# A change to a kernel

A Trainium2 kernel in Tile. Each change is traced through the code before it is run; then its result is given, and at the end why.

## The inputs

From the reference program:

~~~python
kernel_name = 'mk_cond_resid_d2_seqx_r2_c85c95'
~~~

The reference program's inputs, by name, type and shape:

~~~text
x: float32 [8, 512, 512]
cond_1024: float32 [8, 512]
L0_cond_base_layer: float32 [512, 512]
L0_cond_w1: float32 [512, 512]
L0_cond_b1: float32 [512]
L0_cond_w2: float32 [512, 8192]
L0_cond_b2: float32 [8192]
L0_cond_ln_g: float32 [512]
L0_cond_ln_b: float32 [512]
L1_cond_router_W: float32 [1024, 8]
L1_cond_router_bias: float32 [8]
L1_cond_w1: float32 [512, 1024]
L1_cond_w3: float32 [512, 1024]
L1_cond_w2: float32 [1024, 512]
L1_cond_W1e: float32 [8, 512, 512]
L1_cond_W2e: float32 [8, 512, 512]
~~~

## The kernel

This version passes the check below.

~~~python
from contextlib import ExitStack
import concourse.bass as bass
import concourse.tile as tile
from concourse import mybir
from concourse.masks import make_identity
from concourse._compat import with_exitstack
F32 = mybir.dt.float32
F16 = mybir.dt.float16
I32 = mybir.dt.int32
U32 = mybir.dt.uint32
AF = mybir.ActivationFunctionType
ALU = mybir.AluOpType
AX = mybir.AxisListType
P = 128
D = 512
NB = 8
NT = 32
NE = 8
HS = 1024
RANK = 8
NSLOT = 71
NFULL = 64
WHERE = 8
AHEAD = 1
PIECES = (1, 3, 4)
LATE = (2, 10)
ASIDE0 = (1, 3)
NST = 5
PRE = (0, 5, 3, 4, 1)
POST = (2, 6, 7)
LN_EPS = 1e-5
SX = 16.0
SBASE = 16.0
SXA = 64.0
SH = 64.0
SW = 1024.0
SZ = 4.0
SG = 0.25
PASSES = ((0, 0), (0, 1), (1, 0))
@with_exitstack
def cond_resid_kernel(
    ctx: ExitStack,
    tc: tile.TileContext,
    x: bass.AP,
    cond: bass.AP,
    base_layer: bass.AP,
    c_w1: bass.AP,
    c_b1: bass.AP,
    c_w2: bass.AP,
    c_b2: bass.AP,
    ln_g: bass.AP,
    ln_b: bass.AP,
    router_W: bass.AP,
    router_bias: bass.AP,
    s_w1: bass.AP,
    s_w3: bass.AP,
    s_w2: bass.AP,
    W1e: bass.AP,
    W2e: bass.AP,
    out: bass.AP,
):
    nc = tc.nc
    PSUM = bass.MemoryType.PSUM
    xf = x.flatten_outer_dims()
    cst = ctx.enter_context(tc.tile_pool(name="cst", bufs=1, side="left"))
    big = ctx.enter_context(tc.tile_pool(name="big", bufs=1, side="left"))
    dram = ctx.enter_context(tc.tile_pool(name="dram", bufs=1, space=bass.MemoryType.DRAM))
    ps = ctx.enter_context(tc.tile_pool(name="ps", bufs=1, space=PSUM))
    x2d = dram.tile([NT * P, 2 * D], F16, name="x2d")
    bd = dram.tile([NB * 4 * P, D], F32, name="bd")
    yd = dram.tile([NSLOT * P, D], F32, name="yd")
    def bank(tag, bufs, name, shape=(P, 512), dtype=F32):
        return ps.tile(list(shape), dtype, tag=tag, bufs=bufs, name=name)
    def split(hi, lo, src, scale):
        last = split_hi(hi, src, scale)
        split_lo(hi, lo, src, scale)
        return last
    def split_hi(hi, src, scale):
        return nc.scalar.activation(hi, src, AF.Copy, scale=scale)
    def split_lo(hi, lo, src, scale):
        nc.vector.scalar_tensor_tensor(lo, src, scale, hi, op0=ALU.mult, op1=ALU.subtract)
    def split_aside(hi, lo, src, scale):
        nc.scalar.activation(src, src, AF.Copy, scale=scale)
        nc.scalar.activation(hi, src, AF.Copy)
        nc.gpsimd.tensor_tensor(lo, src, hi, op=ALU.subtract)
    identF = cst.tile([P, P], F32, name="identF")
    make_identity(nc, identF)
    bias8 = cst.tile([P, NE], F32, name="bias8")
    s_all = cst.tile([P, NT, NE], F32, name="s_all")
    r16 = cst.tile([P, 4, 16], F16, name="r16")
    tb = cst.tile([P, NB, NE], F32, name="tb")
    sl = cst.tile([P, 2, NT], U32, name="sl")
    gate = cst.tile([P, 2, NT], F32, name="gate")
    ids = cst.tile([P, NSLOT], U32, name="ids")
    eidx = cst.tile([1, NSLOT + 1], I32, name="eidx")
    xt = big.tile([P, NB, 4, 2, 4, P], F16, name="xt")
    ws1 = big.tile([P, 2, 4, HS], F16, name="ws1")
    ws3 = big.tile([P, 2, 4, HS], F16, name="ws3")
    ws2 = big.tile([P, 2, 8, D], F16, name="ws2")
    wk = ctx.enter_context(tc.tile_pool(name="wk", bufs=1, side="left", reuse_waits="tile"))
    w2e = xt.rearrange("p e t h c m -> p e (t h c m)").rearrange("p e (h c o) -> p e h c o", h=2, c=4)
    room = [w[:, h].rearrange("p c n -> p (c n)")[:, k * 2048 : (k + 1) * 2048] for w in (ws1, ws3) for h in range(2) for k in range(2)]
    w2st, w2hl = room[:NST], [v.rearrange("p (h w) -> p h w", h=2) for v in room[NST:]]
    w2st = [v.bitcast(F32) for v in w2st]
    ws2v = ws2.rearrange("p a f o -> p (a f o)")
    y0a = ws2v[:, 4096:8192].bitcast(F32).rearrange("p (t o) -> p t o", t=4)
    def transposed(dst, src):
        return nc.sync.dma_start_transpose(dst, src)
    def stile(tag, bufs, name, shape=(P, D), dtype=F32):
        return wk.tile(list(shape), dtype, tag=tag, bufs=bufs, name=name)
    def shared_blocks(blocks):
        prev = None
        def second(lo, hi):
            b, f, a, py, _ = prev
            for t in range(lo, hi):
                for i, (ha, hw) in enumerate(PASSES):
                    nc.tensor.matmul(
                        py[t],
                        a[:, ha, t * P : (t + 1) * P],
                        ws2[:, hw, f, :],
                        start=(f == 0 and i == 0),
                        stop=(f == 7 and i == 2),
                    )
        def finished():
            b, f, _, py, finish = prev
            if f == 7:
                for t in range(4):
                    finish(b, t, py[t])
        py = None
        for b, xsrc, finish in blocks:
            for f in range(8):
                pp = []
                for i, w in enumerate((ws1, ws3)):
                    pp.append(bank(("p1", "p3")[i], 1, f"pp{b}_{f}_{i}"))
                    n = 0
                    for c in range(4):
                        for hw, hx in PASSES:
                            nc.tensor.matmul(
                                pp[i],
                                w[:, hw, c, f * P : (f + 1) * P],
                                xsrc[:, :, hx, c, :],
                                start=(n == 0),
                                stop=(n == 11),
                            )
                            n += 1
                    if i == 0:
                        s = stile("s", 2, f"s{b}_{f}")
                        mark["act"] = nc.scalar.activation(s, pp[0], AF.Silu, scale=1.0 / SW)
                    yield b, f, i
                mark["dve"] = nc.vector.tensor_tensor(s, pp[1], s, op=ALU.mult)
                a = stile("aT", 2, f"a{b}_{f}", (P, 2, D), F16)
                split(a[:, 0, :], a[:, 1, :], s, SG / SW)
                if prev is not None:
                    second(0, 2)
                    yield b, f, 2
                    second(2, 4)
                    finished()
                    yield b, f, 3
                if f == 0:
                    py = [bank("py", 4, f"py{b}_{t}") for t in range(4)]
                prev = (b, f, a, py, finish)
        yield None
        second(0, 4)
        finished()
    mark = {}
    KS = 1.0 / (SG * SW * 3.0)
    spot = cst.tile([P, 1], F32, name="spot")
    def warm_table(func, after=None):
        with tc.issue_after(after.ins) if after is not None else ExitStack():
            nc.scalar.activation(spot, identF[:, 0:1], func)
    rest = {}
    def preload(b, t):
        if t < 4 and b != PRE[-1]:
            rest[b, t] = wtile("xg", 3, f"rest{b}_{t}", (P, 2 * D), F16)
            r0 = b * 512 + t * P
            nc.sync.dma_start(rest[b, t], x2d[r0 : r0 + P, :])
    def finish_pre(b, t, py):
        r0 = b * 512 + t * P
        acc = stile("fx", 3, f"facc{b}_{t}")
        if b == PRE[-1]:
            if t % 2:
                nc.scalar.activation(acc, py, AF.Copy, scale=KS)
            else:
                nc.vector.tensor_scalar_mul(acc, py, KS)
        else:
            xh = rest.pop((b, t))
            nc.vector.scalar_tensor_tensor(acc, py, KS, xh[:, 0:D], op0=ALU.mult, op1=ALU.add)
            nc.vector.tensor_tensor(acc, acc, xh[:, D : 2 * D], op=ALU.add)
            preload(b, t + 3)
        nc.sync.dma_start(bd[r0 : r0 + P, :], acc)
    with ExitStack() as c12:
        p12 = c12.enter_context(tc.tile_pool(name="p12", bufs=1, side="right", reuse_waits="tile"))
        identH = p12.tile([P, P], F16, name="identH")
        nc.vector.tensor_copy(identH, identF)
        y0r = p12.tile([P, 2, 4, D], F32, name="y0r")
        def y0_of(b, t):
            if b == 0:
                return y0a[:, t, :]
            if b < 3:
                return y0r[:, b - 1, t, :]
            return early(b + 3)[:, t, :]
        b1sb = p12.tile([P, 4], F32, name="b1sb")
        rwsb = p12.tile([P, 8, NE], F32, name="rwsb")
        b2sb = p12.tile([P, 2, 4, RANK], F32, name="b2sb")
        bw = p12.tile([P, 2, 4, D], F16, name="bw")
        def early(b):
            v = xt[:, b].rearrange("p t h c m -> p (t h c m)").bitcast(F32)
            return v.rearrange("p (c o) -> p c o", c=4)
        def base_weights(c):
            st = early(5)[:, c, :]
            nc.sync.dma_start(st, base_layer[c * P : (c + 1) * P, :])
            d = st[:, c * P : (c + 1) * P]
            nc.vector.scalar_tensor_tensor(d, identF, 2.0, d, op0=ALU.mult, op1=ALU.add)
            split(bw[:, 0, c, :], bw[:, 1, c, :], st, SBASE)
        def x_load(b, h):
            xs = p12.tile([P, 2, D], F32, tag="stg", bufs=4, name=f"xs{b}_{h}")
            r0 = b * 512 + h * 256
            nc.sync.dma_start(xs, xf[r0 : r0 + 256, :].rearrange("(t p) c -> p t c", p=P))
            return xs
        def x_turn(b, t, xs):
            pt = bank("tr", 2, f"xp{b}_{t}", (P, 4, P))
            for c in range(4):
                nc.tensor.transpose(pt[:, c, :], xs[:, c * P : (c + 1) * P], identF)
            split(xt[:, b, t, 0], xt[:, b, t, 1], pt, SX)
        def x_block(b):
            for h in range(2):
                xs = x_load(b, h)
                for i in range(2):
                    x_turn(b, 2 * h + i, xs[:, i, :])
        def base_mm(po, b, t, stop, part=(0, 12)):
            for n in range(*part):
                hx, hb = PASSES[n % 3]
                nc.tensor.matmul(
                    po,
                    xt[:, b, t, hx, n // 3, :],
                    bw[:, hb, n // 3, :],
                    start=(n == 0),
                    stop=(stop and n == 11),
                )
        def base_block(b):
            for t in range(4):
                po = bank(("p1", "p3")[t % 2], 1, f"pb{b}_{t}")
                base_mm(po, b, t, True)
                nc.scalar.activation(y0_of(b, t), po, AF.Copy, scale=1.0 / (SX * SBASE))
        ones8 = p12.tile([NB, P], F32, name="ones8")
        nc.vector.memset(ones8, 1.0)
        four = early(6)[:, 0, 256 : 256 + NB]
        nc.vector.tensor_reduce(
            four, identF.rearrange("p (c m) -> p m c", c=4)[:, 0:NB, :], AX.X, ALU.add
        )
        opening = c12.enter_context(ExitStack())
        opening.enter_context(
            tc.manual_schedule(engines={mybir.EngineType.DVE, mybir.EngineType.Activation})
        )
        cond_sb = p12.tile([NB, D], F32, tag="x2", bufs=2, name="cond_sb")
        gb = w2hl[-1][:NB].rearrange("p h w -> p (h w)").bitcast(F32).rearrange("p (a d) -> p a d", a=2)
        warm_table(AF.Sqrt)
        for t in range(4):
            xs = p12.tile([P, D], F32, tag="stg", bufs=4, name=f"xs0_{t}")
            nc.sync.dma_start(xs, xf[t * P : (t + 1) * P, :])
            base_weights(t)
            if t == 0:
                nc.sync.dma_start(cond_sb, cond)
                nc.sync.dma_start(gb[:, 0, :], ln_g[None, :].to_broadcast([NB, D]))
                nc.sync.dma_start(gb[:, 1, :], ln_b[None, :].to_broadcast([NB, D]))
            x_turn(0, t, xs)
            if t == 2:
                cT = early(6)[:, 0, 0:256].rearrange("p (i c m) -> p i c m", i=2, c=4)
                nc.gpsimd.memset(cT, 0.0)
                pct = bank("py", 4, "pct", (P, 2, 4, NB))
                for i, src in enumerate((ae, cond_sb)):
                    for c in range(4):
                        nc.tensor.transpose(pct[:, i, c, :], src[:, c * P : (c + 1) * P], identF[:NB, :NB])
                nc.vector.tensor_copy(cT[:, :, :, 0:NB], pct)
            if t == 1:
                stats = p12.tile([NB, 6], F32, name="stats")
                nc.vector.bn_stats(stats, cond_sb)
                mv = p12.tile([NB, 2], F32, name="mv")
                nc.vector.bn_aggr(mv, stats)
                ve = p12.tile([NB, 1], F32, name="ve")
                nc.vector.tensor_scalar_add(ve, mv[:, 1:2], LN_EPS)
                rec = p12.tile([NB, 1], F32, name="rec")
                nc.vector.reciprocal(rec, ve)
                rs0 = p12.tile([NB, 1], F32, name="rs0")
                nc.scalar.activation(rs0, rec, AF.Sqrt)
                warm_table(AF.Gelu)
                tn = p12.tile([NB, 1], F32, name="tn")
                nc.vector.tensor_mul(tn, rs0, rs0)
                nc.vector.tensor_mul(tn, tn, ve)
                nc.vector.tensor_scalar(tn, tn, -0.5, 1.5, op0=ALU.mult, op1=ALU.add)
                rs = p12.tile([NB, 1], F32, name="rs")
                nc.vector.tensor_mul(rs, rs0, tn)
                ae = p12.tile([NB, D], F32, tag="x2", bufs=2, name="ae")
                nc.vector.tensor_scalar(ae, cond_sb, mv[:, 0:1], rs, op0=ALU.subtract, op1=ALU.mult)
                nc.vector.tensor_mul(ae, ae, gb[:, 0, :])
                nc.vector.tensor_add(ae, ae, gb[:, 1, :])
        w1st = early(7)
        for h in range(2):
            nc.sync.dma_start(
                w1st[:, 2 * h : 2 * h + 2, :],
                c_w1[h * 256 : (h + 1) * 256, :].rearrange("(c p) j -> p c j", p=P),
            )
        with nc.allow_non_contiguous_dma(reason="small vectors"):
            nc.sync.dma_start(b1sb, c_b1.rearrange("(c p) -> p c", p=P))
        phc = bank("py", 4, "phc")
        for c in range(4):
            nc.tensor.matmul(
                phc[32 * c : 32 * c + 32, :], cT[:, 0, c, :], w1st[:, c, :], start=True, stop=True
            )
        hc = p12.tile([P, D], F32, tag="x2", bufs=2, name="hc")
        nc.scalar.activation(hc, phc, AF.Copy)
        pht = bank("py", 4, "pht", (P, 4, NB))
        for j in range(4):
            nc.tensor.matmul(pht[:, j, :], hc[:, j * P : (j + 1) * P], four, start=True, stop=True)
        hF = p12.tile([P, 4, NB], F32, name="hF")
        opening.close()
        for j in range(4):
            nc.scalar.activation(hF[:, j, :], pht[:, j, :], AF.Gelu, bias=b1sb[:, j : j + 1])
        h16 = p12.tile([P, 4, 16], F16, name="h16")
        split(h16[:, :, 0:8], h16[:, :, 8:16], hF, SH)
        x_block(1)
        with nc.allow_non_contiguous_dma(reason="small vectors"):
            nc.sync.dma_start(rwsb, router_W.rearrange("(c p) e -> p c e", p=P))
            nc.sync.dma_start(b2sb, c_b2.rearrange("(a c p r) -> p a c r", a=2, p=P, r=RANK))
        nc.sync.dma_start(bias8, router_bias[None, :].to_broadcast([P, NE]))
        split(r16[:, :, 0:8], r16[:, :, 8:16], rwsb[:, 0:4, :], SW)
        ptl = bank("py", 4, "ptl", (NB, NE))
        for c in range(4):
            nc.tensor.matmul(
                ptl, cT[:, 1, c, 0:NB], rwsb[:, 4 + c, :], start=(c == 0), stop=(c == 3)
            )
        tl = p12.tile([NB, NE], F32, name="tl")
        nc.vector.tensor_copy(tl, ptl)
        tld = p12.tile([NB, NB, NE], F32, name="tld")
        nc.vector.tensor_tensor(
            tld,
            tl[:, None, :].to_broadcast([NB, NB, NE]),
            identF[:NB, :NB, None].to_broadcast([NB, NB, NE]),
            op=ALU.mult,
        )
        ptb = bank("py", 4, "ptb", (P, NB, NE))
        nc.tensor.matmul(ptb, ones8, tld, start=True, stop=True)
        nc.vector.tensor_copy(tb, ptb)
        pxw = [bank("py", 4, f"pxw{a}", (P, 4, RANK, 16)) for a in range(2)]
        xab = [p12.tile([P, NB, 4 * RANK], F32, tag="sz", bufs=6, name=f"xab{a}") for a in range(2)]
        xbp = p12.tile([P, NB, 4, P], F16, name="xbp")
        xap = p12.tile([P, NB, 4, 32], F16, name="xap")
        nc.gpsimd.memset(xap.rearrange("p b c m -> p (b c m)").bitcast(F32), 0.0)
        nc.gpsimd.memset(xbp.rearrange("p b c m -> p (b c m)").bitcast(F32), 0.0)
        xbt = p12.tile([P, NB, D], F16, name="xbt")
        def w2_piece(n):
            a, ch, kc = n // 16, (n // 4) % 4, n % 4
            st, wh = w2st[n % NST], w2hl[n % (8 - NST)]
            c0 = a * 4096 + ch * 1024
            nc.sync.dma_start(st, c_w2[kc * P : (kc + 1) * P, c0 : c0 + 1024])
            split(wh[:, 0, :], wh[:, 1, :], st, SW)
            for r in range(RANK):
                for hw in range(2):
                    nc.tensor.matmul(
                        pxw[a][:, ch, r, :],
                        wh[:, hw, :].rearrange("p (d r) -> p r d", r=RANK)[:, r, :],
                        h16[:, kc, :],
                        start=(ch == 0 and kc == 0 and r == 0 and hw == 0),
                        stop=(ch == 3 and kc == 3 and r == RANK - 1 and hw == 1),
                        skip_group_check=True,
                    )
        def w2_end(a):
            xr = p12.tile([P, 4 * RANK, NB], F32, tag="x2", bufs=2, name=f"xr{a}")
            nc.vector.tensor_reduce(
                xr, pxw[a].rearrange("p c r (h b) -> p (c r) b h", h=2), AX.X, ALU.add
            )
            nc.vector.scalar_tensor_tensor(
                xab[a].rearrange("p b m -> p m b"),
                xr,
                1.0 / (SH * SW),
                b2sb[:, a].rearrange("p c r -> p (c r)")[:, :, None].to_broadcast([P, 4 * RANK, NB]),
                op0=ALU.mult,
                op1=ALU.add,
            )
        def parts(a, dst, bs, lo):
            v = xab[a][:, bs].rearrange("p b (c r) -> p (b c) r", c=4)
            d = dst[:, bs].rearrange("p b c m -> p (b c) m")
            nc.scalar.activation(d[:, :, 0:8], v, AF.Copy, scale=SXA)
            nc.vector.scalar_tensor_tensor(
                d[:, :, lo : lo + 8], v, SXA, d[:, :, 0:8], op0=ALU.mult, op1=ALU.subtract
            )
            return d
        def xa_parts():
            d = parts(0, xap, slice(0, NB), 8)
            nc.vector.tensor_copy(d[:, :, 16:32], d[:, :, 0:16])
        def xb_parts(bs):
            d = parts(1, xbp, bs, 16)
            nc.vector.tensor_copy(d[:, :, 8:16], d[:, :, 0:8])
            nc.vector.tensor_copy(d[:, :, 24:32], d[:, :, 16:24])
            nc.vector.tensor_copy(d[:, :, 32:64], d[:, :, 0:32])
            nc.vector.tensor_copy(d[:, :, 64:128], d[:, :, 0:64])
        def xb_turn(b):
            pt = bank("tr", 2, f"xbtp{b}", (P, 4, P), F16)
            for c in range(4):
                nc.tensor.transpose(pt[:, c, :], xbp[:, b, c, :], identH)
            nc.vector.tensor_copy(xbt[:, b, :], pt.rearrange("p c o -> p (c o)"))
        szs = {}
        def lowrank_z(b, tag="tr", bufs=2):
            pz = bank(tag, bufs, f"pz{b}")
            for c in range(4):
                for q in range(4):
                    nc.tensor.matmul(
                        pz[32 * q : 32 * q + 32, :],
                        xap[:, b, c, :],
                        xt[:, b, :, q % 2, c, :],
                        start=(c == 0),
                        stop=(c == 3),
                    )
            szs[b] = sz = p12.tile([P, 512], F16, tag="sz", bufs=6, name=f"sz{b}")
            k = SZ / (SX * SXA)
            nc.scalar.activation(sz, pz, AF.Copy, scale=k)
            nc.vector.scalar_tensor_tensor(
                sz[64:, :], pz[64:, :], k, sz[64:, :], op0=ALU.mult, op1=ALU.subtract
            )
        for b in range(5):
            if b:
                x_block(b + 1)
            for n in range(8 * b - 1 if b else 0, 8 * b + 7):
                if n < 32:
                    w2_piece(n)
                    if n == 15:
                        w2_end(0)
                        xa_parts()
            base_block(b)
        def x2_begin(b, t, fused, po):
            nc.tensor.matmul(po, szs[b][:, t * P : (t + 1) * P], xbt[:, b, :], start=not fused, stop=True)
            if fused:
                return po, 1.0 / (SX * SBASE)
            x2 = p12.tile([P, D], F32, tag="x2", bufs=2, name=f"x2_{b}_{t}")
            nc.vector.scalar_tensor_tensor(
                x2, po, 1.0 / (SZ * SXA), y0_of(b, t), op0=ALU.mult, op1=ALU.add
            )
            return x2, 1.0
        def x2_end(b, t, x2, scale):
            xh = p12.tile([P, 2, D], F16, tag="x2h", bufs=4, name=f"x2h{b}_{t}")
            split_hi(xh[:, 0, :], x2, scale)
            if b == 0 and t in ASIDE0:
                nc.gpsimd.tensor_tensor(xh[:, 1, :], x2, xh[:, 0, :], op=ALU.subtract)
            else:
                split_lo(xh[:, 0, :], xh[:, 1, :], x2, scale)
            r0 = b * 512 + t * P
            xh = xh.rearrange("p h c -> p (h c)")
            mark["turn"] = transposed(xt[:, b, t].rearrange("p h c m -> p (h c) m"), xh)
            if b:
                nc.sync.dma_start(x2d[r0 : r0 + P, :], xh)
            else:
                stores.append((x2d[r0 : r0 + P, :], xh))
        stores = []
        def x2_tile(b, t, fused):
            po = bank("tr", 2, f"pl{b}_{t}")
            if fused:
                base_mm(po, b, t, False)
            x2_end(b, t, *x2_begin(b, t, fused, po))
        def scores(b):
            prt = bank("tr", 2, f"prt{b}", (P, 4, 16))
            for t in range(4):
                for c in range(4):
                    for hx in range(2):
                        nc.tensor.matmul(
                            prt[:, t, :],
                            xt[:, b, t, hx, c, :],
                            r16[:, c, :],
                            start=(c == 0 and hx == 0),
                            stop=(c == 3 and hx == 1),
                        )
            lg = s_all[:, 4 * b : 4 * b + 4, :]
            nc.vector.tensor_reduce(lg, prt.rearrange("p t (h e) -> p t e h", h=2), AX.X, ALU.add)
            nc.vector.scalar_tensor_tensor(
                lg,
                lg,
                1.0 / SW,
                tb[:, b : b + 1, :].to_broadcast([P, 4, NE]),
                op0=ALU.mult,
                op1=ALU.add,
            )
        def x_late(b, t):
            room = p12.tile([P, 2, D], F32, tag="stg", bufs=4, name=f"xs{b}_{t}")
            xs, xh = room[:, 0, :], room[:, 1, :].bitcast(F16).rearrange("p (h c) -> p h c", h=2)
            r0 = b * 512 + t * P
            nc.sync.dma_start(xs, xf[r0 : r0 + P, :])
            xlate[b, t] = xs, xh
        xlate = {}
        def x_late_split(b, t):
            xs, xh = xlate[b, t]
            split_aside(xh[:, 0, :], xh[:, 1, :], xs, SX)
        def x_late_turn(b, t):
            _, xh = xlate.pop((b, t))
            transposed(
                xt[:, b, t].rearrange("p h c m -> p (h c) m"), xh.rearrange("p h c -> p (h c)")
            )
        def load_shared(n):
            if n < 8:
                w, dst, c = (s_w1, ws1, n) if n < 4 else (s_w3, ws3, n - 4)
                src = w[c * P : (c + 1) * P, :]
                hi, lo = dst[:, 0, c, :], dst[:, 1, c, :]
                if n in (6, 7):
                    pieces = []
                    for i in range(2):
                        cols = slice(i * D, (i + 1) * D)
                        tag, bufs = ("fx", 3) if n == 6 or i == 0 else ("aT", 2)
                        st = stile(tag, bufs, f"wst{n}_{i}")
                        nc.sync.dma_start(st, src[:, cols])
                        pieces.append((hi[:, cols], lo[:, cols], st))
                    return pieces
                if n in (4, 5):
                    st = ws2v[:, (n - 4) * 2048 : (n - 3) * 2048].bitcast(F32)
                else:
                    st = p12.tile([P, 1024], F32, tag="stg", bufs=4, name=f"wst{n}")
                nc.sync.dma_start(st, src)
                return [(hi, lo, st)]
            st = p12.tile([P, 1024], F32, tag="stg", bufs=4, name=f"wst{n}")
            f = 2 * (n - 8)
            sv = st.rearrange("p (f o) -> p f o", f=2)
            nc.sync.dma_start(
                sv, s_w2[f * P : (f + 2) * P, :].rearrange("(f p) o -> p f o", p=P)
            )
            return [(ws2[:, 0, f : f + 2, :], ws2[:, 1, f : f + 2, :], sv)]
        def each(how, pieces):
            for hi, lo, st in pieces:
                how(*((hi,) if how is split_hi else (hi, lo)), st, SW)
        def base5(t, part=(0, 12)):
            if t == len(pls):
                pls.append(bank("py", 4, f"pl5_{t}"))
            base_mm(pls[t], 5, t, False, part)
        pls = []
        ctx.enter_context(tc.manual_schedule(engines={mybir.EngineType.PE}))
        with tc.manual_schedule(
            engines={mybir.EngineType.DVE, mybir.EngineType.Activation}
        ):
            ws = [load_shared(n) for n in range(8)]
            w2_end(1)
            each(split_aside, ws[2])
            xb_parts(slice(0, 1))
            lowrank_z(0)
            base5(0)
            xb_turn(0)
            each(split_hi, ws[0])
            each(split_aside, ws[3])
            base5(1, (0, 4))
            pl0 = [bank("p1", 1, "pl0_0"), bank("p3", 1, "pl0_1")]
            pl0 += [bank("tr", 2, f"pl0_{t}") for t in (2, 3)]
            each(split_lo, ws[0])
            x2s = [x2_begin(0, t, False, pl0[t]) for t in range(2)]
            for t in range(4):
                x2_end(0, t, *x2s.pop(0))
                if t < 2:
                    x2s.append(x2_begin(0, t + 2, False, pl0[t + 2]))
                if t == 1:
                    each(split_hi, ws[1])
            each(split_hi, ws[4])
            with tc.issue_after(mark["turn"].ins):
                for st in stores:
                    nc.sync.dma_start(*st)
            ws.append(load_shared(8))
            base5(1, (4, 12))
            each(split_lo, ws[1])
            each(split_lo, ws[4])
            base5(2)
            each(split_aside, ws[7])
            each(split, ws[5])
            base5(3)
            each(split, ws[6])
            warm_table(AF.Silu)
            lowrank_z(5)
            xb_parts(slice(1, NB))
            each(split, ws[8])
        def x2_block5():
            for t in range(4):
                x2_end(5, t, *x2_begin(5, t, True, pls[t]))
        order = (3, 4, 1, 2, 6, 7)
        steps = [[], [(xb_turn, 5), (xb_turn, 3)], [(x2_block5,), (scores, 0)]]
        steps += [[(lowrank_z, 3)]]
        for i, b in enumerate(order):
            steps += [[(x2_tile, b, t, b > 5)] for t in range(4)]
            steps[-1].append((scores, order[i - 1] if i else 5))
            if b != 7:
                steps[-2].append((lowrank_z, order[i + 1]))
                steps[-3].append((xb_turn, order[i + 1]))
        pieces = [load_shared(n) for n in range(9, 12)]
        slot = 0
        flow = shared_blocks([(b, xt[:, b], finish_pre) for b in PRE])
        slot_order = ctx.enter_context(ExitStack())
        slot_order.enter_context(tc.manual_schedule(engines={mybir.EngineType.Activation}))
        for _, f, place in flow:
            if pieces and slot in PIECES:
                each(split_aside, pieces.pop(0))
            for step, *args in steps.pop(0) if steps else ():
                step(*args)
            for k, act in enumerate((x_late, x_late_split, x_late_turn)):
                for i, b in enumerate((6, 7)):
                    t = slot - LATE[i] - 3 * k
                    if 0 <= t < 4:
                        act(b, t)
            slot += 1
            if (f, place) == (7, 3):
                break
        slot_order.close()
        assert not steps
    p3 = ctx.enter_context(tc.tile_pool(name="p3", bufs=1, side="right", reuse_waits="tile"))
    w1t = p3.tile([P, NE, 2, 4, D], F16, name="w1t")
    w1v = w1t.rearrange("p e h c o -> p e (h c o)")
    def wtile(tag, bufs, name, shape=(P, D), dtype=F32):
        return p3.tile(list(shape), dtype, tag=tag, bufs=bufs, name=name)
    def dispatch():
        spare = w1v[:, 6:8].rearrange("p e n -> p (e n)")
        A, B = (
            spare[:, n : n + 1024].bitcast(F32).rearrange("p (a n) -> p a n", a=2)
            for n in (5120, 6144)
        )
        C = spare[:, 7168:8192].rearrange("p (a n) -> p a n", a=4)
        made = [0]
        def scratch(n, dtype, c=w1v[:, 3]):
            k = n * (1 if dtype == F16 else 2)
            made[0] += k
            v = c[:, made[0] - k : made[0]]
            return v if dtype == F16 else v.bitcast(dtype)
        iotaI, tokI = scratch(P, I32), scratch(NT, I32)
        iotaF, tokF, iotaH = scratch(P, F32), scratch(NT, F32), scratch(P, F16)
        ones, tri = scratch(P, F16), scratch(P, F16)
        idf = scratch(2 * NT, F32).rearrange("p (t k) -> p t k", k=2)
        d8 = scratch(6 * NE, F32).rearrange("p (i e) -> p i e", e=NE)
        n8 = scratch(NE, I32)
        nc.gpsimd.iota(iotaI, pattern=[[1, P]], base=0, channel_multiplier=0)
        nc.gpsimd.iota(tokI, pattern=[[P, NT]], base=-2048, channel_multiplier=1)
        nc.vector.tensor_copy(iotaF, iotaI)
        nc.vector.tensor_copy(iotaH, iotaI)
        nc.vector.tensor_copy(tokF, tokI)
        nc.vector.memset(ones, 1.0)
        nc.gpsimd.affine_select(
            out=tri,
            in_=ones,
            compare_op=ALU.is_gt,
            fill=0.0,
            base=0,
            pattern=[[1, P]],
            channel_multiplier=-1,
        )
        cn, sc = A[:, 0, :], A[:, 1, :]
        slm, tmp = B[:, 0, :], B[:, 1, :]
        nc.scalar.activation(s_all, s_all, AF.Sigmoid)
        sel = A[:, 0, :].rearrange("p (t e) -> p t e", e=NE)
        nc.vector.tensor_tensor(
            sel, s_all, bias8[:, None, :].to_broadcast([P, NT, NE]), op=ALU.add
        )
        mx = A[:, 1, :].rearrange("p (t e) -> p t e", e=NE)
        ix = B[:, 0, :].rearrange("p (t e) -> p t e", e=NE).bitcast(U32)
        for t in range(NT):
            nc.vector.max(mx[:, t, :], sel[:, t, :])
            nc.vector.max_index(ix[:, t, :], mx[:, t, :], sel[:, t, :])
            if t % 8 == 7:
                yield
        nc.vector.tensor_copy(idf, ix[:, :, 0:2])
        te = lambda a: a.rearrange("p (t e) -> p t e", e=NE)
        et = lambda a: a.rearrange("p (e t) -> p e t", t=NT)
        for k in range(2):
            nc.vector.tensor_tensor(
                te(C[:, k, :]),
                iotaF[:, None, 0:NE].to_broadcast([P, NT, NE]),
                idf[:, :, k : k + 1].to_broadcast([P, NT, NE]),
                op=ALU.is_equal,
            )
        nc.vector.tensor_add(C[:, 2, :], C[:, 0, :], C[:, 1, :])
        for _ in range(4):
            yield
        pd = bank("tr", 2, "pd", (P, 2, 256))
        nc.tensor.matmul(pd[:, 0, :], tri, C[:, 2, :], start=True, stop=True)
        nc.tensor.matmul(pd[:, 1, :], ones, C[:, 2, :], start=True, stop=True)
        nc.vector.tensor_copy(et(cn), te(pd[:, 1, :]).rearrange("p t e -> p e t"))
        nc.vector.tensor_tensor_scan(sc, cn, cn, 0.0, op0=ALU.add, op1=ALU.max)
        yield
        send, ne, nt, tinc, adj = (d8[:, i, :] for i in range(5))
        nc.vector.tensor_copy(send, et(sc)[:, :, NT - 1])
        nc.vector.tensor_copy(ne[:, 0:1], send[:, 0:1])
        nc.vector.tensor_tensor(ne[:, 1:], send[:, 1:], send[:, : NE - 1], op=ALU.subtract)
        nc.vector.tensor_scalar_add(n8, ne, 127.0)
        nc.vector.tensor_single_scalar(n8, n8, 7, op=ALU.logical_shift_right)
        nc.vector.tensor_copy(nt, n8)
        nc.vector.tensor_tensor_scan(tinc, nt, nt, 0.0, op0=ALU.add, op1=ALU.max)
        nc.vector.tensor_tensor(adj, tinc, nt, op=ALU.subtract)
        nc.vector.scalar_tensor_tensor(adj, adj, 128.0, ne, op0=ALU.mult, op1=ALU.add)
        nc.vector.tensor_tensor(adj, adj, send, op=ALU.subtract)
        yield
        nc.vector.tensor_tensor(sc, sc, cn, op=ALU.subtract)
        nc.vector.tensor_tensor(
            et(sc), et(sc), adj[:, :, None].to_broadcast([P, NE, NT]), op=ALU.add
        )
        nc.vector.tensor_tensor(
            te(slm), te(pd[:, 0, :]), et(sc).rearrange("p e t -> p t e"), op=ALU.add
        )
        yield
        E = A.rearrange("p a (n k t) -> p (a n) k t", k=2, t=NT)
        slf, sk = E[:, 0], E[:, 1]
        qrf, den = E[:, 2:4], E[:, 4:6].rearrange("p a b t -> p (a b) t")
        qr = E[:, 6:8].bitcast(U32)
        for k in range(2):
            nc.vector.tensor_tensor(tmp, slm, C[:, k, :], op=ALU.mult)
            nc.vector.tensor_reduce(slf[:, k, :], te(tmp), AX.X, ALU.add)
        yield
        nc.vector.tensor_copy(sl, slf)
        nc.vector.tensor_single_scalar(qr[:, 0], sl, 7, op=ALU.logical_shift_right)
        nc.vector.tensor_single_scalar(qr[:, 1], sl, 127, op=ALU.bitwise_and)
        nc.vector.tensor_copy(qrf, qr)
        cmp = (
            B[0:1].rearrange("p a b -> p (a b)").bitcast(F16)[:, : NSLOT * NE]
        ).rearrange("p (j e) -> p j e", e=NE)
        nc.vector.tensor_tensor(
            cmp,
            iotaF[0:1, 0:NSLOT, None].to_broadcast([1, NSLOT, NE]),
            tinc[0:1, None, :].to_broadcast([1, NSLOT, NE]),
            op=ALU.is_ge,
        )
        ef = C[0:1, 3, :].bitcast(F32)[:, :NSLOT]
        nc.vector.tensor_reduce(ef, cmp, AX.X, ALU.add)
        nc.vector.tensor_scalar_min(eidx[:, :NSLOT], ef, float(NE - 1))
        nc.vector.tensor_copy(eidx[:, NSLOT:], tinc[0:1, NE - 1 : NE])
        yield
        rt = w1v[:, 4:6].rearrange("p e (n m) -> p (e n) m", m=P)
        qt = spare[:, : 2 * NT * NSLOT]
        qt = qt.rearrange("p (n j) -> p n j", j=NSLOT)
        H = NT // 4
        for k in range(2):
            for i in range(4):
                n0, ts = k * NT + i * H, slice(i * H, (i + 1) * H)
                nc.vector.tensor_tensor(
                    rt[:, n0 : n0 + H],
                    iotaH[:, None, :].to_broadcast([P, H, P]),
                    qrf[:, 1, k, ts, None].to_broadcast([P, H, P]),
                    op=ALU.is_equal,
                )
                yield
                q = qt[:, n0 : n0 + H]
                nc.vector.tensor_tensor(
                    q,
                    iotaH[:, None, :NSLOT].to_broadcast([P, H, NSLOT]),
                    qrf[:, 0, k, ts, None].to_broadcast([P, H, NSLOT]),
                    op=ALU.is_equal,
                )
                nc.vector.tensor_tensor(
                    q, q, tokF[:, ts, None].to_broadcast([P, H, NSLOT]), op=ALU.mult
                )
                yield
        for k in range(2):
            nc.vector.tensor_tensor(
                tmp, s_all.rearrange("p t e -> p (t e)"), C[:, k, :], op=ALU.mult
            )
            nc.vector.tensor_reduce(sk[:, k, :], te(tmp), AX.X, ALU.add)
        yield
        nc.vector.tensor_add(den[:, 0], sk[:, 0], sk[:, 1])
        nc.vector.tensor_scalar_add(den[:, 1], den[:, 0], 1e-9)
        nc.vector.reciprocal(den[:, 2], den[:, 1])
        nc.vector.tensor_single_scalar(den[:, 1], den[:, 0], 1e-9, op=ALU.is_gt)
        nc.vector.tensor_scalar(den[:, 3], den[:, 1], -0.5, 0.5, op0=ALU.mult, op1=ALU.add)
        nc.vector.tensor_mul(den[:, 2], den[:, 2], den[:, 1])
        for k in range(2):
            nc.vector.tensor_mul(gate[:, k, :], sk[:, k, :], den[:, 2])
            nc.vector.tensor_add(gate[:, k, :], gate[:, k, :], den[:, 3])
        nc.vector.tensor_scalar_mul(gate, gate, 1.0 / 3.0)
        for _ in range(6):
            yield
        pa = bank("tr", 2, "pa", (P, NSLOT))
        for n in range(2 * NT):
            nc.tensor.matmul(pa, rt[:, n], qt[:, n], start=(n == 0), stop=(n == 2 * NT - 1))
        nc.vector.tensor_scalar_add(ids, pa, 2048.0)
    def load_expert(src, dst, e, c):
        st = wtile("hT", 4, f"est{e}_{c}")
        nc.sync.dma_start(st, src[e, c * P : (c + 1) * P, :])
        split(dst[:, e, 0, c, :], dst[:, e, 1, c, :], st, SW)
    xgs, xts = {}, {}
    def gather(xg, j):
        nc.gpsimd.indirect_dma_start(
            out=xg,
            out_offset=None,
            in_=x2d,
            in_offset=bass.IndirectOffsetOnAxis(ap=ids[:, j : j + 1], axis=0),
        )
    def ex_gather(j):
        xgs[j] = wtile("xg", 3, f"xg{j}", (P, 2 * D), F16)
        gather(xgs[j], j)
    def ex_turn(j, xT):
        xts[j] = xT
        transposed(xT.rearrange("p h c m -> p (h c) m"), xgs.pop(j))
    for _ in range(3):
        next(flow)
    scores(7)
    sort = dispatch()
    loads = [(W1e, w1t, e, c) for e in range(3) for c in range(4)]
    loads += [(W2e, w2e, e, c) for e in POST for c in range(4)]
    tail = [(W1e, w1t, e, c) for e in range(3, NE) for c in range(4)]
    zero = wtile("hT", 4, "zero")
    nc.gpsimd.memset(zero, 0.0)
    nc.sync.dma_start(
        yd[NFULL * P :, :].rearrange("(n p) o -> p n o", p=P),
        zero[:, None, :].to_broadcast([P, NSLOT - NFULL, D]),
    )
    preload(PRE[0], 0)
    preload(PRE[0], 1)
    preload(PRE[0], 2)
    for at in flow:
        if at is None:
            break
        b, f, place = at
        if (b, f, place) == (PRE[-1], 7, 2):
            warm_table(AF.Gelu, mark["act"])
        if (b, f, place) == (PRE[-1], 6, 3):
            for j in range(2):
                ex_gather(j)
            ex_turn(0, wtile("hT", 4, "xgt0", (P, 2, 4, P), F16))
        if (f, place) == (7, 0):
            for t in range(3):
                preload(b, t)
        if next(sort, 0) == 0:
            loads += tail
            tail = []
        if f == 1 and place == 0 and b != PRE[0]:
            done = PRE[PRE.index(b) - 1]
            loads += [(W2e, w2e, done, c) for c in range(4)]
        if place in (1, 3) and loads:
            load_expert(*loads.pop(0))
    assert not tail
    loads += [(W2e, w2e, PRE[-1], c) for c in range(4)]
    while loads:
        load_expert(*loads.pop(0))
    def ex_mm(po, lhs, w, ev):
        n = 0
        for c in range(4):
            for hx, hw in PASSES:
                nc.tensor.matmul(
                    po,
                    lhs[:, hx, c, :],
                    w[:, bass.ds(ev, 1), hw, c, :].rearrange("p a o -> p (a o)"),
                    start=(n == 0),
                    stop=(n == 11),
                )
                n += 1
    LAG = 2
    hts, evs = {}, {}
    def ex_up(j, po, xT, g, hh, hT):
        evs[j] = nc.tensor.value_load(eidx[0:1, j : j + 1], min_val=0, max_val=NE - 1)
        ex_mm(po, xT, w1t, evs[j])
        nc.scalar.activation(g, po, AF.Gelu, scale=1.0 / SW)
        mark["act"] = split(hh[:, 0, :], hh[:, 1, :], g, 1.0)
        transposed(hT.rearrange("p h c m -> p (h c) m"), hh.rearrange("p h c -> p (h c)"))
    def ex_down(i, po, hT, y):
        ex_mm(po, hT, w2e, evs.pop(i))
        nc.scalar.activation(y, po, AF.Copy, scale=1.0 / SW)
        nc.sync.dma_start(yd[i * P : (i + 1) * P, :], y)
    def ex_first(j):
        ph = bank(("p1", "p3")[j % 2], 1, f"ph{j}")
        g = stile("s", 2, f"g{j}")
        hh = stile("fx", 3, f"hh{j}", (P, 2, D), F16)
        hts[j] = wtile("hT", 4, f"ht{j}", (P, 2, 4, P), F16)
        ex_up(j, ph, xts.pop(j), g, hh, hts[j])
    def ex_second(i):
        po = bank("py", 4, f"pe{i}")
        ex_down(i, po, hts.pop(i), stile("s", 2, f"y{i}"))
    def ex_x(j):
        if j == 2:
            xT = wtile("hT", 4, f"xgt{j}", (P, 2, 4, P), F16)
        else:
            xT = stile("aT", 2, f"xgt{j}", (P, 2, 4, P), F16)
        ex_turn(j, xT)
    more = nc.values_load(eidx[0:1, NSLOT : NSLOT + 1], min_val=NFULL, max_val=NSLOT)
    def ex_more():
        xg = wtile("xg", 3, "xgm", (P, 2 * D), F16)
        xT = stile("aT", 2, "xtm", (P, 2, 4, P), F16)
        hT = [wtile("hT", 4, f"htm{i}", (P, 2, 4, P), F16) for i in range(2)]
        g = stile("s", 2, "gm")
        hh = stile("fx", 3, "hhm", (P, 2, D), F16)
        y = stile("fx", 3, "ym")
        ph = [bank(t, 1, f"ph{t}m") for t in ("p1", "p3")]
        po = bank("py", 4, "pom")
        def some(lo, hi):
            for j in range(lo, hi + 1):
                if j < hi:
                    gather(xg, j)
                    transposed(xT.rearrange("p h c m -> p (h c) m"), xg)
                    ex_up(j, ph[j % 2], xT, g, hh, hT[j % 2])
                if j > lo:
                    ex_down(j - 1, po, hT[(j - 1) % 2], y)
        with tc.If(more > NFULL):
            some(NFULL, NFULL + 2)
            with tc.If(more > NFULL + 2):
                some(NFULL + 2, NSLOT)
    with tc.manual_schedule(engines={mybir.EngineType.Pool}):
        for j in range(NFULL + LAG):
            if j == WHERE:
                ex_more()
            if j + 2 < NFULL:
                ex_gather(j + 2)
            if j == 0:
                ex_x(1)
            if j + 2 < NFULL and j < AHEAD or j + 1 < NFULL and j > AHEAD:
                ex_x(j + 2 if j < AHEAD else j + 1)
            if j < NFULL:
                ex_first(j)
            if j == 0:
                for _ in flow:
                    pass
            if j == NFULL - 1:
                warm_table(AF.Silu, mark["act"])
            if j >= LAG:
                ex_second(j - LAG)
    np_ = len(POST)
    rows = w1v[:, np_:].rearrange("p e n -> p (e n)").bitcast(F32).rearrange(
        "p (n o) -> p n o", o=D
    )
    nrow = [0]
    def row():
        nrow[0] += 1
        return rows[:, 4 + (nrow[0] - 1) % (4 * (NE - np_) - 4), :]
    def fetch(n):
        ys = []
        if n // 4 in POST:
            acc = rows[:, n % 4, :]
        else:
            acc = row()
            nc.sync.dma_start(acc, bd[n * P : (n + 1) * P, :])
        if n // 4 in POST + PRE[-1:]:
            xh = row().bitcast(F16)
            nc.sync.dma_start(xh, x2d[n * P : (n + 1) * P, :])
            if n // 4 in POST:
                nc.gpsimd.tensor_tensor(acc, xh[:, 0:D], xh[:, D : 2 * D], op=ALU.add)
            else:
                nc.gpsimd.tensor_tensor(acc, acc, xh[:, 0:D], op=ALU.add)
                nc.gpsimd.tensor_tensor(acc, acc, xh[:, D : 2 * D], op=ALU.add)
        for k in range(2):
            y = row()
            nc.gpsimd.indirect_dma_start(
                out=y,
                out_offset=None,
                in_=yd,
                in_offset=bass.IndirectOffsetOnAxis(ap=sl[:, k, n : n + 1], axis=0),
            )
            ys.append(y)
        return n, acc, ys
    def add_experts(n, acc, ys):
        with tc.issue_after(mark["dve"].ins):
            for k in range(2):
                nc.vector.scalar_tensor_tensor(
                    acc, ys[k], gate[:, k, n : n + 1], acc, op0=ALU.mult, op1=ALU.add
                )
    def result(n, acc):
        nc.sync.dma_start(out[n * P : (n + 1) * P, :], acc)
    accs = {}
    def finish_post(b, t, py):
        n = b * 4 + t
        acc = accs.pop(n)
        nc.vector.scalar_tensor_tensor(acc, py, KS, acc, op0=ALU.mult, op1=ALU.add)
        result(n, acc)
    for i, b in enumerate(POST):
        for t in range(4):
            r0 = b * 512 + t * P
            transposed(
                w1v[:, i, t * 1024 : (t + 1) * 1024].rearrange("p (i m) -> p i m", m=P),
                x2d[r0 : r0 + P, :],
            )
    pre = [4 * b + t for b in PRE for t in range(4)]
    queue = pre[:6] + [4 * POST[0] + t for t in range(4)] + pre[6:14]
    queue += [4 * POST[1] + t for t in range(4)] + pre[14:]
    queue += [4 * POST[2] + t for t in range(4)]
    turned = [w1v[:, i].rearrange("p (t h c m) -> p t h c m", t=4, h=2, c=4) for i in range(3)]
    fetched = []
    places = 0
    for at in shared_blocks([(b, turned[i], finish_post) for i, b in enumerate(POST)]):
        if at is None:
            continue
        places += 1
        if places % 2 == 0 and queue and (len(queue) > 4 or places > 68):
            fetched.append(fetch(queue.pop(0)))
        if places % 2 == 1 and (len(fetched) > 3 or fetched and not queue):
            n, acc, ys = fetched.pop(0)
            add_experts(n, acc, ys)
            if n // 4 in POST:
                accs[n] = acc
            else:
                result(n, acc)
    assert not queue and not fetched
_INS = [
    "x",
    "cond_1024",
    "L0_cond_base_layer",
    "L0_cond_w1",
    "L0_cond_b1",
    "L0_cond_w2",
    "L0_cond_b2",
    "L0_cond_ln_g",
    "L0_cond_ln_b",
    "L1_cond_router_W",
    "L1_cond_router_bias",
    "L1_cond_w1",
    "L1_cond_w3",
    "L1_cond_w2",
    "L1_cond_W1e",
    "L1_cond_W2e",
]
_OUTS = [((NT * P, D), "float32")]
def kernel(**inputs):
    import numpy as _np
    import concourse.bacc as _bacc
    import concourse.tile as _tile
    from concourse import mybir as _mybir
    from concourse.bass_utils import run_bass_kernel_spmd as _run
    nc = _bacc.Bacc("TRN2", target_bir_lowering=False, num_devices=1)
    arrays, args = {}, []
    for name in _INS:
        a = _np.ascontiguousarray(inputs[name])
        arrays[f"in_{name}_dram"] = a
        args.append(
            nc.dram_tensor(
                f"in_{name}_dram", a.shape, _mybir.dt.from_np(a.dtype), kind="ExternalInput"
            ).ap()
        )
    for i, (shape, dtype) in enumerate(_OUTS):
        dt = _mybir.dt.from_np(_np.dtype(dtype))
        args.append(nc.dram_tensor(f"out_{i}_dram", shape, dt, kind="ExternalOutput").ap())
    with _tile.TileContext(nc) as tc:
        cond_resid_kernel(tc, *args)
    r = _run(nc, [arrays], core_ids=[0])
    return r.results[0]["out_0_dram"].reshape(NB, NT * P // NB, D)
~~~

## The check

Each version is built for the chip and then run in the instruction-level simulator with its race detector on. The run must end, and the outputs must be finite and agree with the reference within bounds. A version can fail by a data race, a semaphore race, a deadlock, NaN or inf, wrong values, a read of memory that it has not written, or a refusal by the build. The simulator fills memory that was never written with NaN and refuses most reads of bytes that still belong to an earlier tile. Tile gives a tile its slot at its first write; tiles of one tag take their slots in the order in which the code first writes them, while other ready work may be reordered; a deadlock over slots is found when the kernel is built.

## Change 1, to the kernel above

~~~diff
--- before.py
+++ after.py
@@ -22,6 +22,7 @@
 NFULL = 64
 WHERE = 8
 AHEAD = 1
+LAST, CUT = 2, 5
 PIECES = (1, 3, 4)
 LATE = (2, 10)
 ASIDE0 = (1, 3)
@@ -237,11 +238,14 @@
                     start=(n == 0),
                     stop=(stop and n == 11),
                 )
-        def base_block(b):
-            for t in range(4):
-                po = bank(("p1", "p3")[t % 2], 1, f"pb{b}_{t}")
-                base_mm(po, b, t, True)
-                nc.scalar.activation(y0_of(b, t), po, AF.Copy, scale=1.0 / (SX * SBASE))
+        def base_tile(b, t, part=(0, 12)):
+            if part[0] == 0:
+                i = (4 * b + t + 1) % 3
+                pbs[b, t] = pbx if i == 2 else bank(("p1", "p3")[i], 1, f"pb{b}_{t}")
+            base_mm(pbs[b, t], b, t, True, part)
+            if part[1] == 12:
+                nc.scalar.activation(y0_of(b, t), pbs.pop((b, t)), AF.Copy, scale=1.0 / (SX * SBASE))
+        pbs = {}
         ones8 = p12.tile([NB, P], F32, name="ones8")
         nc.vector.memset(ones8, 1.0)
         four = early(6)[:, 0, 256 : 256 + NB]
@@ -316,7 +320,8 @@
         opening.close()
         for j in range(4):
             nc.scalar.activation(hF[:, j, :], pht[:, j, :], AF.Gelu, bias=b1sb[:, j : j + 1])
-        h16 = p12.tile([P, 4, 16], F16, name="h16")
+        h16 = p12.tile([P, 4, 32], F16, name="h16")
+        nc.gpsimd.memset(h16.rearrange("p c m -> p (c m)").bitcast(F32), 0.0)
         split(h16[:, :, 0:8], h16[:, :, 8:16], hF, SH)
         x_block(1)
         with nc.allow_non_contiguous_dma(reason="small vectors"):
@@ -341,7 +346,16 @@
         ptb = bank("py", 4, "ptb", (P, NB, NE))
         nc.tensor.matmul(ptb, ones8, tld, start=True, stop=True)
         nc.vector.tensor_copy(tb, ptb)
-        pxw = [bank("py", 4, f"pxw{a}", (P, 4, RANK, 16)) for a in range(2)]
+        pxr = bank("py", 4, "pxr", (P, 2, 4, 2, 4, NB))
+        pxw = {}
+        pbx = bank("py", 4, "pbx")
+        parts16 = p12.tile([P, 2, NB], F32, name="parts16")
+        nc.vector.tensor_reduce(
+            parts16,
+            identF.rearrange("p (w r q b) -> p r b w q", w=2, r=2, b=NB),
+            AX.XY,
+            ALU.add,
+        )
         xab = [p12.tile([P, NB, 4 * RANK], F32, tag="sz", bufs=6, name=f"xab{a}") for a in range(2)]
         xbp = p12.tile([P, NB, 4, P], F16, name="xbp")
         xap = p12.tile([P, NB, 4, 32], F16, name="xap")
@@ -354,24 +368,27 @@
             c0 = a * 4096 + ch * 1024
             nc.sync.dma_start(st, c_w2[kc * P : (kc + 1) * P, c0 : c0 + 1024])
             split(wh[:, 0, :], wh[:, 1, :], st, SW)
-            for r in range(RANK):
-                for hw in range(2):
-                    nc.tensor.matmul(
-                        pxw[a][:, ch, r, :],
-                        wh[:, hw, :].rearrange("p (d r) -> p r d", r=RANK)[:, r, :],
-                        h16[:, kc, :],
-                        start=(ch == 0 and kc == 0 and r == 0 and hw == 0),
-                        stop=(ch == 3 and kc == 3 and r == RANK - 1 and hw == 1),
-                        skip_group_check=True,
-                    )
+            if kc == 0:
+                pxw[a, ch] = bank("py", 4, f"pxw{a}_{ch}")
+            px = pxw[a, ch]
+            wv = wh.rearrange("p w (d s r) -> p w s d r", s=2, r=4)
+            for q in range(4):
+                nc.tensor.matmul(
+                    px[32 * q : 32 * q + 32, :],
+                    h16[:, kc, :],
+                    wv[:, q // 2, q % 2],
+                    start=(kc == 0),
+                    stop=(kc == 3),
+                )
+            if kc == 3:
+                sb = p12.tile([P, 4, P], F32, tag="x2", bufs=2, name=f"xw{a}_{ch}")
+                nc.scalar.activation(sb.rearrange("p r d -> p d r"), px.rearrange("p (d r) -> p d r", r=4), AF.Copy)
+                for r in range(4):
+                    nc.tensor.matmul(pxr[:, a, ch, :, r, :], sb[:, r, :], parts16, start=True, stop=True)
         def w2_end(a):
-            xr = p12.tile([P, 4 * RANK, NB], F32, tag="x2", bufs=2, name=f"xr{a}")
-            nc.vector.tensor_reduce(
-                xr, pxw[a].rearrange("p c r (h b) -> p (c r) b h", h=2), AX.X, ALU.add
-            )
             nc.vector.scalar_tensor_tensor(
                 xab[a].rearrange("p b m -> p m b"),
-                xr,
+                pxr[:, a].rearrange("p c s r b -> p (c s r) b"),
                 1.0 / (SH * SW),
                 b2sb[:, a].rearrange("p c r -> p (c r)")[:, :, None].to_broadcast([P, 4 * RANK, NB]),
                 op0=ALU.mult,
@@ -426,7 +443,8 @@
                     if n == 15:
                         w2_end(0)
                         xa_parts()
-            base_block(b)
+            for t in range(4 if b < 4 else LAST):
+                base_tile(b, t)
         def x2_begin(b, t, fused, po):
             nc.tensor.matmul(po, szs[b][:, t * P : (t + 1) * P], xbt[:, b, :], start=not fused, stop=True)
             if fused:
@@ -537,11 +555,12 @@
             each(split_aside, ws[2])
             xb_parts(slice(0, 1))
             lowrank_z(0)
-            base5(0)
+            for t in range(LAST, 3):
+                base_tile(4, t)
             xb_turn(0)
             each(split_hi, ws[0])
             each(split_aside, ws[3])
-            base5(1, (0, 4))
+            base_tile(4, 3, (0, CUT))
             pl0 = [bank("p1", 1, "pl0_0"), bank("p3", 1, "pl0_1")]
             pl0 += [bank("tr", 2, f"pl0_{t}") for t in (2, 3)]
             each(split_lo, ws[0])
@@ -557,7 +576,9 @@
                 for st in stores:
                     nc.sync.dma_start(*st)
             ws.append(load_shared(8))
-            base5(1, (4, 12))
+            base_tile(4, 3, (CUT, 12))
+            base5(0)
+            base5(1)
             each(split_lo, ws[1])
             each(split_lo, ws[4])
             base5(2)
~~~

### Trace

1. Hunks in order.
 - New constants `LAST, CUT = 2, 5`.
 - `base_block` becomes `base_tile`, rotating over banks p1, p3 and one held tile `pbx`, with split parts.
 - `h16` widens to [P,4,32], with a Pool memset.
 - `pxw` becomes a dict of banks. `pxr`, `pbx` (tag py, 4 bufs) and `parts16` (p12) are new.
 - `w2_piece` swaps operands: four M=32 matmuls, an ACT copy into `sb` (tag x2), then four fp32 matmuls into `pxr`.
 - `w2_end` reads `pxr` directly.
 - The b=4 base tiles 2 and 3 move into the manual block, and `base5(0)`, `base5(1)` move later.

2. `base_tile` rotation: i = (4b+t+1)%3. (0,0) gives 1 (p3), (0,1) gives 2 (`pbx`), (0,2) gives 0 (p1). (3,3) gives 1, (4,0) gives 2, (4,1) gives 0, (4,2) gives 1, (4,3) gives 2. `pbx` is rewritten every third tile with `start=(n == 0)`, after the ACT read of the previous result; Tile orders that write after read on one tile. All 19 other tiles have a `pbs` entry popped at `part[1] == 12`. For (4,3), (0,5) creates the entry and (5,12) finds and pops it, so n runs 0..11 exactly once, with start at 0 and stop at 11. What PE does in between goes to p1, p3 and tr, so no other start clears the bits of `pbx`.

3. Who writes the new rows of `h16`? The memset view is 128 fp16 = 64 fp32 per partition, all of it. The split then writes columns 0:8 and 8:16; columns 16:32 stay zero. The memset precedes the split in code on the same tile, so Tile orders them.

4. The first product. `wh` is [P,2,1024], and (d s r) is 128·2·4 = 1024. `wv[:, q // 2, q % 2]` is [P,128,4], 512 columns, for an output of [32,512] at partitions 32q. Operands are fp16, and the column tiles start at 0/32/64/96. Do four open groups in one bank destroy each other? The Trainium skill's PSUM page says a first_mm clears only the bank × the quadrants written, and that groups in different quadrants are independent. Each q owns one quadrant, so kc=0..3 accumulates correctly. The rows cover 128 partitions and the columns 512, so the ACT read finds no unwritten element.

5. The fold. Partition of `px` = 64w + 32s + 8h + b, with h 0 for hi, 1 for lo, 2 and 3 zero. `"p (w r q b) -> p r b w q"` with w=2, r=2, b=8 gives q=4, so its r is s and its q is h. Reducing XY sums over w and h: `parts16[p, s, b]` is 1 where p carries that s and b. Example p=105 = 64+32+8+1: s=1, b=1, correct. Is the input AP legal? It has four free dimensions, (32,2),(1,8),(64,2),(8,4); the Trainium skill's SBUF page describes the operand as a 4-D layout with the partition count held separately, so four fit. Both tensors are fp32 SBUF.

6. Second product: `sb[:, r, :]` is [128,128] indexed [partition, d], so the output is d by (s,b), [128,2,8], into `pxr[:, a, ch, :, r, :]`. `pxr` holds 2·4·2·4·8 = 512 fp32, exactly one bank. Each matmul has start and stop; a later start clears bits but not data, and no element is added to afterwards, so earlier results survive. Original column r8 = 4s + r, and `"p c s r b -> p (c s r) b"` gives m = 8c + r8, the old order. `w2_end` has one PSUM input and one broadcast SBUF input, shapes [P,32,8]. hi·hi, hi·lo, lo·hi and lo·lo are summed, as before.

7. `sb` is [P,4,128] fp32, 2048 bytes, equal to the x2 slot. The ACT output permuted as [P,128,4] matches `px` viewed as [P,128,4]. x2 order is cond_sb, ae, hc, then eight `sb`, then x2_0_0. hc is released by the pht matmuls, and each `sb` by its four matmuls, so two slots always drain.

8. Could tag py deadlock? First writes: pxw0_0 (n=0), pxr (n=3), pxw0_1 (n=4), pbx (base tile 0,1), pxw0_2 (n=8). By n=8 pxw0_0 has only its ACT copy outstanding, emitted at n=3. The chunk tiles alternate through two slots while pxr and pbx hold two. Slots come from a free pool, so the long lives do not block. pls0 follows pxw1_3, and needs no held slot.

9. pls0..3 need all four. pxr is freed by `w2_end(1)` at the block's head; pbx by the ACT evacuation of (4,3), emitted before `base5(0)` in both the PE and ACT manual orders. In those orders, (4,2) in p3 is evacuated before `pl0[1]` takes p3, and (4,1) in p1 earlier still. `x2_begin(0, ...)` therefore waits only on instructions ahead of it. No cycle appears.

10. Late evacuations: y0 of (4,2), (4,3) goes to `early(7)`, i.e. xt[:,7]. Its first reader is x2_tile of b=4 in steps slots 8 to 11, and x_late_turn for 7 starts at slot 16. The write comes before both; Tile tracks the region.

11. Space. cst 3072, big 114688, wk 14336: 132096. p12 was 79904 with 32-byte rounding (y0r and stg 16384 each; bw, xbp, xbt, x2h 8192 each; sz 6144; x2 4096; xap 2048; small tiles the rest). h16 adds 128 and `parts16` 64, giving 80096. Total 212192, against about 212800: about 600 bytes left. PSUM tags stay 1+1+4+2 = 8 banks.

12. `pxr[:, 0]` is read by DVE while PE later writes `pxr[:, 1]` in the same bank. The PSUM page makes such overlap a collision, but Tile serializes two engines on one bank of one tensor.

13. The riskiest access is the shared `pxr` bank beside the two rotating chunk banks. It is closed by `start=True, stop=True` on every write and by the release of each chunk after its copy. No fault was found; the forecast is a pass, with the narrow SBUF margin as the residual doubt.

Verdict before the run: it passes the check (chance of passing: 86 in 100).

### Result

The version passed the check.

## Why change 1 passed

A near version deadlocked:

~~~text
DeadlockException: Deadlock detected!
Tile pl0_1_1020 (needed by I-1027, InstMatmult from kernel.py::449) is waiting for a slot of tag 'p3' of pool 'ps' (bufs=1); all of that tag's slots are held by pb4_3_1013.
Tile wst11_1168 (needed by I-1169, InstDMACopy from kernel.py::537) is waiting for a slot of tag 'stg' of pool 'p12' (bufs=4); all of that tag's slots are held by wst10_1166, wst1_943, wst8_1058, wst9_1164.
If the tiles on a line above must be live at the same time, raise bufs= for their tag or give some of them another tag.
  line 1042, in kernel: with _tile.TileContext(nc) as tc:
~~~

From that version to this one:

~~~diff
--- before.py
+++ after.py
@@ -241,5 +241,5 @@
         def base_tile(b, t, part=(0, 12)):
             if part[0] == 0:
-                i = (4 * b + t) % 3
+                i = (4 * b + t + 1) % 3
                 pbs[b, t] = pbx if i == 2 else bank(("p1", "p3")[i], 1, f"pb{b}_{t}")
             base_mm(pbs[b, t], b, t, True, part)
~~~

The easiest place to break is the accumulation left open across the `pl0` tiles. `base_tile(4, 3, (0, CUT))` runs 5 of 12 matmuls. Then `pl0` takes `p1` and `p3`, each with one buffer. Only later does `base_tile(4, 3, (CUT, 12))` finish the tile and emit the ACT copy that frees its bank.

`i = (4 * b + t + 1) % 3` keeps this right: 20 % 3 = 2, so the open tile sits in `pbx`, a `py` bank. Tiles (4,1) and (4,2) give 0 and 1; their copies stand before `pl0` claims `p1` and `p3`.

In the near version 19 % 3 = 1 put (4,3) in `p3`. The message says `pl0_1_1020` waits for `p3`, held by `pb4_3_1013`. PE order is manual there, so the matmul on `pl0_1` must precede the seven that finish `pb4_3`, and only the copy after those releases it: a cycle. The `stg` line likely follows from it. `wst1` is still held because `each(split_hi, ws[1])` comes after `x2_end(0, 1, ...)`, which needs `pl0_1`.

The deciding rule, that a tag's slot frees only after the holder's last access, comes from the message and Tile's slot allocation; the order comes from the code.

The trace in hindsight. Steps 2 and 9 decided it: (4,3) gives 2, hence `pbx`, and (4,2) in `p3` is copied out before `pl0[1]`. Recounted: 20 base tiles, p12 at 80096 bytes, total 212192, about 600 bytes spare; `pxr` is 512 fp32. Step 13 ranked the shared `pxr` bank as riskiest, while the near run broke on the bank of the split tile, which step 9 had closed. The pass settles the doubts over the SBUF margin, the four-dimensional `parts16` reduce and the `py` slots for the build and the simulator. It settles nothing about the chip.

To carry over. When an accumulation is split so that other work runs between its parts in a manual engine order, compute which single-buffer PSUM tag the open tile lands on, and check that no tile written between the parts needs that tag.
